# A change to a kernel

A Trainium2 kernel in raw Bass for eight cores. Each change is traced through the code before it is run; then its result is given, and at the end why.

## The inputs

From the reference program:

~~~python
kernel_name = 'mk_seq_postln_d1_jaxref_1024_e2a92d'
~~~

The reference program's inputs, by name, type and shape, before any split over the cores:

~~~text
L0_attn_x: float32 [1, 16384, 1024]
L0_attn_time_mix_k: float32 [1, 1, 1024]
L0_attn_time_mix_v: float32 [1, 1, 1024]
L0_attn_time_mix_r: float32 [1, 1, 1024]
L0_attn_time_decay: float32 [16, 64]
L0_attn_time_first: float32 [16, 64]
L0_attn_Wk: float32 [1024, 1024]
L0_attn_Wv: float32 [1024, 1024]
L0_attn_Wr: float32 [1024, 1024]
L0_attn_Wo: float32 [1024, 1024]
L0_attn_ln_g: float32 [1024]
L0_attn_ln_b: float32 [1024]
L0_ffn_gate_w: float32 [8, 1024]
L0_ffn_w_up: float32 [8, 2048, 1024]
L0_ffn_w_down: float32 [8, 1024, 2048]
L0_ffn_expert_bias: float32 [8]
~~~

## The kernel

This version passes the check below. Parts that the changes do not touch are left out, as marked.

~~~python
import contextlib
import numpy as np
import concourse.bass as bass
import concourse.mybir as mybir
from concourse.bass_utils import run_bass_kernel_spmd
F32 = mybir.dt.float32
BF16 = mybir.dt.bfloat16
I32 = mybir.dt.int32
U8 = mybir.dt.uint8
AF = mybir.ActivationFunctionType
ALU = mybir.AluOpType
AX = mybir.AxisListType
NCORES = 8
C = 1024
KC = 8
TC = 2048
WARM = 512
TT = 512
NT = 1 + TC // TT
NE = 8
HID = 2048
HC = HID // 128
LN_EPS = 1e-5
NEG = -1e30
NSUB = TC // 128
# ... lines 26 to 31 stand in the diff
ORDER = [0] + [u for i in range(1, SPLIT) for u in (i, SPLIT + i - 1)]
NLIST = len(ORDER)
assert sorted(ORDER) == list(range(NPAIR))
FIRST = [2 * _n for _n in range(NLIST + 1)]
SET = [int(u >= SPLIT) for u in ORDER]
TURN = [u - SPLIT * int(u >= SPLIT) for u in ORDER]
CST = {}
# ... lines 39 to 45 stand in the diff
CSTW = _n
class Signal:
    def __init__(self, sem, known):
        self.sem = sem
# ... lines 50 to 52 left out
    def up(self, *event, step=1):
        self.n += step
        self.found[event] = self.n
        return self.sem, step
    def at(self, *event):
# ... lines 58 to 73 stand in the diff
    xr_d = nc.dram_tensor("xr", [TC, C], F32, kind="ExternalInput").ap()
    wk_d = nc.dram_tensor("wk", [128, KC * C], F32, kind="ExternalInput").ap()
    wv_d = nc.dram_tensor("wv", [128, KC * C], F32, kind="ExternalInput").ap()
    wr_d = nc.dram_tensor("wr", [128, KC * C], F32, kind="ExternalInput").ap()
    wo_d = nc.dram_tensor("wo", [128, KC * C], F32, kind="ExternalInput").ap()
    wx_d = nc.dram_tensor("wx", [NE * 16 * 128, QE // 4], F32, kind="ExternalInput").ap()
# ... lines 80 to 86 stand in the diff
    with st:
        def sb(name, shape, dt):
            return st.enter_context(nc.sbuf_tensor(name, shape, dt))
        W8 = sb("W8", [128, NSLOT * QE * 2], U8)
        XTN = KC * (TT + 1)
        F8 = sb("F8", [128, 4 * XTN + 6 * 8192 + 4096], U8)
        CONST = sb("CONST", [128, CSTW], F32)
# ... lines 94 to 96 left out
        SMALL = sb("SMALL", [128, 96], F32)
        MASK1 = sb("MASK1", [128, NSUB * NE], BF16)
        MASK2 = sb("MASK2", [128, NSUB * NE], BF16)
        PRE = sb("PRE", [128, 32], BF16)
        CUM = sb("CUM", [128, NE], BF16)
# ... lines 102 to 109 stand in the diff
        WW2 = sb("WW2", [128, NSUB], F32)
        RT = sb("RT", [128, 320], F32)
        EX = sb("EX", [128, 112], F32)
# ... lines 113 to 120 stand in the diff
            return CONST[:, lo + a:(hi if b is None else lo + b)]
        TRI = CONSTB[:, 0:128]
        ONEB = CONSTB[:, 128:256]
        IDB = CONSTB[:, 256:384]
        IDF = c("ident")
        SL = 2 * QE
        SLOT = [W8[:, i * SL:(i + 1) * SL].bitcast(BF16) for i in range(NSLOT)]
        WKT, WVT, WRT, WOT = [w.rearrange("p (k m) -> p k m", k=KC) for w in SLOT[0:4]]
        O = W8[:, 4 * SL:4 * SL + 8192].bitcast(BF16).rearrange("p (k t) -> p k t", k=KC)
        OSQ = W8[:, 4 * SL + 8192:5 * SL].bitcast(BF16).rearrange("p (k t) -> p k t", k=KC)
        ACCG = W8[:, 4 * SL:4 * SL + 4096].bitcast(F32)
        ACCB = W8[:, 4 * SL + 4096:4 * SL + 8192].bitcast(F32)
        MEANW = W8[:, 4 * SL + 8192:4 * SL + 12288].bitcast(F32)
        ONES = W8[:, 4 * SL + 12288:4 * SL + 12800].bitcast(F32)
# ... lines 135 to 140 stand in the diff
        XT = F8[:, 0:4 * XTN].bitcast(F32).rearrange("p (k t) -> p k t", k=KC)
        MK, MV, MR = [[F8[:, 4 * XTN + (2 * i + b) * 8192:4 * XTN + (2 * i + b + 1) * 8192].bitcast(BF16)
# ... lines 143 to 154 stand in the diff
        U = [st.enter_context(nc.psum_tensor(f"U{i}", [128, 1024], F32)) for i in range(4)]
        P = [U[i // 2][:, (i % 2) * 512:(i % 2) * 512 + 512] for i in range(8)]
        PB = [p.bitcast(BF16) for p in P]
        sg = {s: Signal(st.enter_context(nc.semaphore(s)), known and known[s]) for s in SIGNALS}
# ... lines 159 to 165 stand in the diff
            return sg[name].up(*event)
        V, S, T_, G, SY = nc.vector, nc.scalar, nc.tensor, nc.gpsimd, nc.sync
        blk = st.enter_context(nc.Block())
        LAST = NT - 1
        @blk.tensor
        def _(eng):
            def wait(name, *event):
                eng.wait_ge(sg[name].sem, sg[name].at(*event))
            def project(bank, w, x, mc):
                for kc in range(KC):
                    ins = T_.matmul(P[bank], w[:, kc, mc * 128:(mc + 1) * 128], x[:, kc, :],
                                    start=(kc == 0), stop=(kc == KC - 1))
                return ins
            def gate_round(t, m, bank):
                j, half = divmod(m, 2)
                wait("a_x1", t, j)
                for i in range(4):
                    k = half * 4 + i
                    ins = T_.transpose(P[bank][:, i * 128:(i + 1) * 128],
                                       ZX[:, j, k * 128:(k + 1) * 128], IDF)
                ins.then_inc(*up("p_round", t, m))
            def logits(t, j):
                wait("a_gt", t, 2 * j + 1)
                if t > 1 and j == 0:
                    wait("a_score", t - 1)
                    wait("v_dst", t - 1, "d")
                for k in range(KC):
                    ins = T_.matmul(P[7][:, j * 8:(j + 1) * 8], GT[:, k, :],
                                    c("gate", k * 8, k * 8 + 8),
                                    start=(k == 0), stop=(k == KC - 1))
                ins.then_inc(*up("p_logit", t, j))
            def rank(t):
                wait("v_pre", t)
                wait("a_score", t)
# ... lines 200 to 211 stand in the diff
                        wait("a_k", t - 1, KC - 2 + mc)
                    if t > 1 and mc == 0:
                        wait("v_st", t - 1, "mean")
                    project(mc % 2, WKT, MK[b], mc).then_inc(*up("p_k", t, mc))
                    if mc == 0:
                        eng.wait_ge(sem["d_wv"], 16)
# ... lines 218 to 222 left out
                    if t > 1 and mc == 0:
                        wait("v_z", t - 1, 2)
# ... lines 225 to 227 left out
                            eng.wait_ge(sem["d_wr"], 16)
# ... lines 229 to 242 left out
            def stats(t):
# ... lines 244 to 246 left out
                    eng.wait_ge(sem["d_cstb"], 16)
                for j in range(4):
                    for i, src in enumerate((O, OSQ)):
                        for kc in range(KC):
                            ins = T_.matmul(P[0][:, 2 * j + i:2 * j + i + 1],
# ... lines 252 to 254 left out
            def out_proj(t):
                if t == 1:
                    wait("v_wo", KC - 1)
                for j in range(4):
                    if j >= 2:
                        wait("v_z", t, j - 2)
                    for n in range(2):
                        for kc in range(KC):
                            ins = T_.matmul(P[2 + 2 * (j % 2) + n], O[:, kc, j * 128:(j + 1) * 128],
                                            WOT[:, kc, n * 512:(n + 1) * 512],
                                            start=(kc == 0), stop=(kc == KC - 1))
                    ins.then_inc(*up("p_wo", t, j))
            attention(0)
            wait("v_acc", "b", KC - 1)
            wait("v_set", 0)
            for n in range(2):
                T_.matmul(P[4 + n], ONES, ACCG[:, n * 512:(n + 1) * 512], start=True, stop=True)
                ins = T_.matmul(P[6 + n], ONES, ACCB[:, n * 512:(n + 1) * 512],
                                start=True, stop=True)
            ins.then_inc(*up("p_setup"))
            wait("v_wo", KC - 1)
            wait("a_cvec")
            for t in range(1, NT):
                attention(t)
# ... lines 279 to 311 stand in the diff
                q = 4 * SET[n] + quarter
                eng.wait_ge(wsem[q], 64 * (TURN[n] + 1))
                return SLOT[q]
            def up_group(n):
                cols = 256
                wait("a_xt", FIRST[n + 1] - 1)
# ... lines 318 to 329 stand in the diff
                w = weights(n, 2 + half).rearrange("p (k m) -> p k m", k=HC)
                for b in range(2):
                    blk = FIRST[n] + b
# ... lines 333 to 339 stand in the diff
            for blk in range(2):
                rows_t(blk)
            for n in range(NLIST):
                up_group(n)
                for half in range(2):
                    if n + 1 < NLIST:
                        rows_t(FIRST[n + 1] + half)
                    if half == 0:
                        wait("v_h", n, HC - 1)
                    down_half(n, half)
        @blk.vector
        def _(eng):
            def wait(name, *event):
                eng.wait_ge(sg[name].sem, sg[name].at(*event))
# ... lines 354 to 400 left out
                eng.wait_ge(sem["d_wo"], 16)
# ... lines 402 to 429 left out
                V.tensor_tensor(MSQ, MEAN, MEAN, ALU.mult).then_inc(*up("v_st", t, "sq"))
                wait("v_st", t, "sq")
                V.tensor_tensor(VAR, VAR, MSQ, ALU.subtract).then_inc(*up("v_st", t, "var"))
# ... lines 433 to 445 left out
                V.tensor_scalar(mean, s_, 1.0 / C, None, ALU.mult).then_inc(*up("v_ln", t, j, "m"))
                wait("a_sq", t, j)
                wait("v_ln", t, j, "m")
                V.tensor_tensor(sq, mean, mean, ALU.mult).then_inc(*up("v_ln", t, j, "sq"))
# ... lines 450 to 452 left out
                V.tensor_tensor(var, var, sq, ALU.subtract).then_inc(*up("v_ln", t, j, "v"))
# ... lines 454 to 462 left out
            BI, EQ, PR, B2, DD, TM, TN = [RT[:, 32 * i:32 * i + 32] for i in range(1, 8)]
# ... lines 464 to 469 left out
                V.tensor_reduce(M1, by_e(src), AX.X, ALU.max).then_inc(*up("v_mask", t, n, "max"))
# ... lines 471 to 476 left out
                V.tensor_reduce(F1, by_e(PR), AX.X, ALU.max).then_inc(*up("v_mask", t, n, "first"))
# ... lines 478 to 481 left out
            def masks(t):
                q = (t - 1) * 32
                wait("a_score", t)
                V.tensor_tensor(BI, SC, c("eb"), ALU.add).then_inc(*up("v_mask", t, "b"))
                wait("v_mask", t, "b")
                top(t, BI, MASK1[:, q:q + 32], 1)
                V.scalar_tensor_tensor(B2, MASK1[:, q:q + 32], NEG, BI, ALU.mult, ALU.add
                                       ).then_inc(*up("v_mask", t, "b2"))
                wait("v_mask", t, "b2")
                top(t, B2, MASK2[:, q:q + 32], 2)
                if t > 1:
                    wait("p_rank", t - 1)
                V.tensor_tensor(BOTH[:, :], MASK1[:, q:q + 32], MASK2[:, q:q + 32], ALU.add
                                ).then_inc(*up("v_mask", t, "both"))
                V.tensor_copy(PRE[:, 0:8], CUM[:, :]).then_inc(*up("v_mask", t, "p0"))
                wait("v_mask", t, "p0")
                for j in range(1, 5):
                    dst = PRE[:, 8 * j:8 * j + 8] if j < 4 else CUM[:, :]
                    ins = V.tensor_tensor(dst, PRE[:, 8 * j - 8:8 * j], BOTH[:, 8 * j - 8:8 * j],
                                          ALU.add)
                    if j < 4:
                        ins.then_inc(*up("v_mask", t, "p", j))
                        wait("v_mask", t, "p", j)
                    else:
                        ins.then_inc(*up("v_pre", t))
                for i, (m, ww) in enumerate(((MASK1, WW1), (MASK2, WW2))):
                    V.tensor_tensor(TM, m[:, q:q + 32], SC, ALU.mult).then_inc(*up("v_mask", t, "w", i))
                    wait("v_mask", t, "w", i)
                    V.tensor_reduce(ww[:, 4 * t - 4:4 * t], by_e(TM), AX.X, ALU.add
                                    ).then_inc(*up("v_mask", t, "ww", i))
                    wait("v_mask", t, "ww", i)
            def places(t):
                q = (t - 1) * 32
                wait("p_rank", t)
# ... lines 516 to 531 stand in the diff
                mixes(0, kc, "kv")
            wait("a_dec")
            for mc in range(KC):
                chain(0, mc)
            setup()
            for t in range(1, NT):
                for mc in range(KC):
                    chain(t, mc)
# ... lines 540 to 545 stand in the diff
                zed(t, 2)
                norm1b(t, 0)
                norm1(t, 1)
                zed(t, 3)
                norm1b(t, 1)
                norm1(t, 2)
# ... lines 552 to 565 stand in the diff
            K8 = view(RT, 0, [8, 8], [1, 8])
            V.tensor_tensor(K8, view(EX, ROWS, [1, 8], [0, 8]),
                            view(CONST, CST["k256"][0], [0, 8], [1, 8]), ALU.is_gt
                            ).then_inc(*up("v_tab", "over"))
            wait("v_tab", "over")
            V.tensor_reduce(ex(PAIRS), K8, AX.X, ALU.add).then_inc(*up("v_tab", "pairs"))
            wait("v_tab", "pairs")
            V.tensor_tensor(K8, view(EX, PAIRS, [0, 8], [1, 8]),
                            view(CONST, CST["lt"][0], [8, 8], [1, 8]), ALU.mult
                            ).then_inc(*up("v_tab", "lt"))
            wait("v_tab", "lt")
            V.tensor_reduce(ex(BEFORE), K8, AX.X, ALU.add).then_inc(*up("v_tab", "before"))
            wait("v_tab", "before")
            V.tensor_tensor(view(RT, 64, [8, 2], [1, 8]), view(EX, PAIRS, [8, 2], [1, 8]),
                            view(CONST, CST["eq"][0], [0, 2], [1, 8]), ALU.mult
                            ).then_inc(*up("v_tab", "mine"))
            wait("v_tab", "mine")
            V.tensor_reduce(ex(SEL, 2), view(RT, 64, [8, 2], [1, 8]), AX.X, ALU.add
                            ).then_inc(*up("v_tab", "sel"))
            AT, LEFT, PLACE = [ex(SEL + 2 + i, 1) for i in range(3)]
            wait("v_tab", "sel")
            V.scalar_tensor_tensor(LEFT, ex(SEL, 1), -2.0, c("j"), ALU.mult, ALU.add
                                   ).then_inc(*up("v_tab", "left"))
            V.scalar_tensor_tensor(AT, ex(SEL + 1, 1), 2.0, c("j1"), ALU.mult, ALU.add
                                   ).then_inc(*up("v_tab", "at"))
            wait("v_tab", "at")
            V.scalar_tensor_tensor(PLACE, LEFT, 0.0, AT, ALU.is_lt, ALU.mult).then_inc(*up("v_tab", "place"))
# ... lines 593 to 619 stand in the diff
            def tables():
                V.scalar_tensor_tensor(ex(BASE), ex(BEFORE), 256.0, c("e2k"), ALU.mult, ALU.subtract
                                       ).then_inc(*up("v_fin", "base"))
                wait("v_fin", "base")
            def positions(a, m, d, pi):
                V.tensor_tensor(P8, view(m, 0, [8, NSUB], [1, 8]), view(EX, BASE, [0, NSUB], [1, 8]), ALU.mult
                                ).then_inc(*up("v_fin", a, "x"))
                wait("v_fin", a, "x")
                V.tensor_reduce(RT[:, 128:128 + NSUB], P8, AX.X, ALU.add).then_inc(*up("v_fin", a, "base"))
                wait("v_fin", a, "base")
                V.tensor_tensor(pi[:, :], RT[:, 128:128 + NSUB], d[:, :], ALU.add
                                ).then_inc(*up("v_fin", a, "pos"))
                wait("v_fin", a, "pos")
            def squares(n):
# ... lines 634 to 649 stand in the diff
                    rows_out(n, b)
                if n == 4:
                    tables()
                if n == 5:
                    positions("a", MASK1, D1, PI1)
                if n == 10:
                    positions("b", MASK2, D2, PI2)
                if n == 15:
                    for i, ww in enumerate((WW1, WW2)):
                        V.tensor_tensor(ww[:, :], ww[:, :], ww[:, :], ALU.mult
                                        ).then_inc(*up("v_fin", "w2", i))
            wait("v_fin", "w2", 1)
            eng.wait_ge(sem["d_x1in"], 16)
            def col(k, i):
                return LASTS[:, k * NSUB + i:k * NSUB + i + 1]
            def sum_a(i):
                eng.wait_ge(tsem[i], 32)
                V.scalar_tensor_tensor(OUT[:, i, :], YA[:, 2 * i, :], WW1[:, i:i + 1], X1L[:, i, :],
                                       ALU.mult, ALU.add).then_inc(*up("v_z1", i))
            def sum_b(i):
                wait("v_z1", i)
                V.scalar_tensor_tensor(OUT[:, i, :], YA[:, 2 * i + 1, :], WW2[:, i:i + 1], OUT[:, i, :],
                                       ALU.mult, ALU.add, accum_out=col(0, i)
                                       ).then_inc(*up("v_z2", i))
# ... lines 674 to 702 left out
        def _(eng):
            def wait(name, *event):
                eng.wait_ge(sg[name].sem, sg[name].at(*event))
# ... lines 706 to 719 left out
            def gate_copy(t, m, bank):
                half = m % 2
                wait("p_round", t, m)
                if m >= 2:
                    wait("p_logit", t, m // 2 - 1)
                elif t > 1:
                    wait("p_logit", t - 1, 3)
                S.activation(GT[:, 4 * half:4 * half + 4, :].rearrange("p k t -> p (k t)"), P[bank],
                             AF.Copy).then_inc(*up("a_gt", t, m))
# ... lines 729 to 738 left out
                    eng.wait_ge(sem["d_x1"], 16 * 4 * (t - 1))
# ... lines 740 to 750 left out
            eng.wait_ge(sem["d_cst"], 16)
# ... lines 752 to 756 left out
            for t in range(1, NT):
# ... lines 758 to 768 left out
                wait("v_st", t, "var")
                S.activation(STD, VAR, AF.Sqrt).then_inc(*up("a_root", t, "o"))
# ... lines 771 to 773 left out
                square(t, 2)
                normal(t, 1)
                square(t, 3)
# ... lines 777 to 792 stand in the diff
                wait("p_xt", blk)
# ... lines 794 to 800 stand in the diff
            for n in range(NLIST):
                for hb in range(HC):
                    relu(n, hb)
# ... lines 804 to 820 left out
        def _(eng):
            def wait(name, *event):
                eng.wait_ge(sg[name].sem, sg[name].at(*event))
            def delta(t, kc):
                if kc == 0:
                    eng.wait_ge(sem["d_x"], 16 * (t + 1))
# ... lines 827 to 832 left out
                G.tensor_tensor(D[kc % 2], XT[:, kc, 1:TT + 1], XT[:, kc, 0:TT], ALU.subtract
                                ).then_inc(*up("g_d", t, kc))
            def residual(t, j):
                eng.wait_ge(xrsem[j], 16 * t)
# ... lines 837 to 852 stand in the diff
                    m = ORDER.index(ORDER[n] - 1)
                    wait(*(("p_up", m, 7), ("p_up", m, 15), ("p_dn", m, 1, 0), ("p_dn", m, 1, 1))[quarter])
                for k in range(4):
                    col = 16 * ORDER[n] + 4 * quarter + k
                    G.indirect_dma_start(SLOT[q][:, k * 2048:(k + 1) * 2048], None, wx_d,
                                         bass.IndirectOffsetOnAxis(WIDX[:, col:col + 1], 0),
                                         bounds_check=LAST_ROW, oob_is_err=False
                                         ).then_inc(wsem[q], 16)
            def gather(n):
                for b in range(2):
                    blk = FIRST[n] + b
                    if blk >= RING:
                        wait("p_xt", blk - RING)
                    col = 2 * ORDER[n] + b
                    G.indirect_dma_start(XG[:, blk % RING, :], None, x1_d,
# ... lines 868 to 874 stand in the diff
            for kc in range(KC):
                delta(0, kc)
            G.dma_start(WRT, wr_d.rearrange("p (k m) -> p k m", k=KC)).then_inc(sem["d_wr"], 16)
            for kc in range(KC):
                delta(1, kc)
            for t in range(1, NT):
# ... lines 881 to 907 stand in the diff
                    load(n, quarter)
            wait("p_xt", NBLK - 1)
            wait("p_up", NLIST - 1, HC - 1)
# ... lines 911 to 918 stand in the diff
                                         bass.IndirectOffsetOnAxis(pi[:, i:i + 1], 0)
                                         ).then_inc(tsem[i], 16)
            for i in range(NSUB):
                eng.wait_ge(tsem[i], 32)
        @blk.sync
        def _(eng):
            def wait(name, *event):
                eng.wait_ge(sg[name].sem, sg[name].at(*event))
            def x_load(t):
                SY.dma_start(XT, xt_d[t].rearrange("p (k t) -> p k t", k=KC)).then_inc(sem["d_x"], 16)
# ... lines 929 to 937 stand in the diff
            wait("v_mixk", 1, KC - 1)
            wait("v_mixv", 1, KC - 1)
            wait("v_mixr", 1, KC - 1)
            x_load(2)
            for t in range(1, NT):
                for j in range(4):
                    if t == 1:
                        wait("v_wo", KC - 1)
                    else:
                        wait("p_round", t - 1, 2 * j + 1)
                    r = (t - 1) * TT + j * 128
                    SY.dma_start(ZX[:, j, :], xr_d[r:r + 128, :]).then_inc(xrsem[j], 16)
                if t + 2 < NT:
                    wait("v_mixr", t + 1, KC - 1)
                    x_load(t + 2)
                for j in range(4):
                    wait("a_x1b", t, j)
# ... lines 955 to 976 stand in the diff
    nc, again = build_once(counts)
    assert counts == again
    return nc
# ... lines 980 to 984 left out
def kernel(L0_attn_x, L0_attn_time_mix_k, L0_attn_time_mix_v, L0_attn_time_mix_r,
# ... lines 986 to 989 left out
    def put(name, value):
        lo, hi = CST[name]
        cst[:, lo:hi] = value
# ... lines 993 to 1001 left out
    put("b", vec(L0_attn_ln_b))
    gate = np.asarray(L0_ffn_gate_w, np.float32)
    put("gate", gate.T.reshape(KC, 128, NE).transpose(1, 0, 2).reshape(128, KC * NE))
    put("ident", np.eye(128, dtype=np.float32))
# ... lines 1006 to 1012 stand in the diff
    put("j", np.tile(np.arange(16), NE)[:, None])
    put("j1", 1 + np.tile(np.arange(16), NE)[:, None])
    put("iota1", 1 + np.arange(NBLK)[None, :])
    put("erow", np.repeat(16 * 128 * (1 + np.arange(NE)), 16)[:, None])
# ... lines 1017 to 1025 left out
    up = np.asarray(L0_ffn_w_up, np.float32).transpose(0, 2, 1)
# ... lines 1027 to 1037 left out
    for core in range(NCORES):
        lo = core * TC - (WARM + 1)
        hi = (core + 1) * TC
# ... lines 1041 to 1052 left out
~~~

## The check

Each version is built for the chip and then run in the instruction-level simulator with its race detector on. The run must end, and the outputs must be finite and agree with the reference within bounds. A version can fail by a data race, a semaphore race, a deadlock, NaN or inf, wrong values, a read of memory that it has not written, or a refusal by the build. The simulator fills memory that was never written with NaN and refuses most reads of bytes that still belong to an earlier tile. The race detector takes semaphore waits and drains, with what follows from them, as order. Queue order serves between TensorE's matmuls and transposes, except in the row-tile case below; on another engine it does not order a compute instruction's write after an earlier compute instruction's read, whatever the distance. It also counts as data races, when nothing orders them, two engines on one PSUM bank and 32-partition quadrant, reads included; two matmuls from different row tiles of one tiling mode into one bank and quadrant; and two Pool instructions in which different Q7 cores both read or both write the same 16 partitions, the cores being counted from each operand's start partition. A wait on an engine's compute instruction covers its earlier compute instructions. Most reads of SBUF or PSUM bytes last written under another tensor's name are refused, padding included.

## Change 1, to the kernel above

~~~diff
--- before.py
+++ after.py
@@ -26,6 +26,8 @@
 QE = 8192
 NSLOT = 8
 RING = 8
+NRE = 8
+NYB = 8
 NPAIR = 23
 SPLIT = 12
 NBLK = 2 * NPAIR
@@ -39,7 +41,7 @@
 _n = 0
 for _name, _w in (("tmk", 8), ("tmv", 8), ("tmr", 8), ("td", 8), ("tf", 8), ("g", 8), ("b", 8),
                   ("gate", 64), ("ident", 128), ("eb", 32), ("pri", 32), ("ebase", 32),
-                  ("token", 16), ("k256", 8), ("lt", 64), ("eq", 8), ("j", 1), ("j1", 1),
+                  ("p", 1), ("sub", 16), ("iota", 128), ("k256", 8), ("lt", 64), ("eq", 8), ("j", 1), ("j1", 1),
                   ("iota1", NBLK), ("erow", 128), ("wrow", 16), ("e2k", 8)):
     CST[_name] = (_n, _n + _w)
     _n += _w
@@ -58,16 +60,16 @@
         return self.known[event] if self.known is not None else 1
 def view(t, first, *dims, partitions=128):
     return bass.AP(t, first, [[t.shape[1], partitions], *[list(d) for d in dims]])
-SIGNALS = ("p_k", "p_v", "p_r", "p_stat", "p_wo", "p_round", "p_logit", "p_rank", "p_setup", "p_count",
+SIGNALS = ("p_k", "p_v", "p_r", "p_stat", "p_wo", "p_round", "p_logit", "p_rank", "p_setup", "p_count", "p_tok",
            "p_up", "p_dn", "p_xt",
            "a_dec", "a_k", "a_osq", "a_cvec", "a_sq", "a_root", "a_x1b", "a_x1", "a_gt", "a_score",
            "a_relu", "a_xt", "a_ss", "a_sd", "a_out",
            "v_tm", "v_mixk", "v_mixv", "v_mixr", "v_kv", "v_scan", "v_state", "v_wkv", "v_o", "v_acc",
-           "v_wo", "v_st", "v_z", "v_ln", "v_mask", "v_pre", "v_dst", "v_tab", "v_fin", "v_h", "v_yb",
+           "v_wo", "v_st", "v_z", "v_ln", "v_mask", "v_pre", "v_dst", "v_hot", "v_tok", "v_tab", "v_fin", "v_h", "v_yb",
            "v_z1", "v_z2", "v_nm", "v_set",
-           "g_d", "g_x", "g_one")
-LOADS = ("d_cst", "d_cstb", "d_pad", "d_tok", "d_wk", "d_wv", "d_wr", "d_wo", "d_x", "d_x1", "d_sc",
-         "d_xr0", "d_xr1", "d_xr2", "d_xr3", "d_x1in", "d_out", "d_y0", "d_y1", "d_y2")
+           "g_d", "g_x")
+LOADS = ("d_cst", "d_cstb", "d_pre", "d_wk", "d_wv", "d_wr", "d_wo", "d_x", "d_x1",
+         "d_xr0", "d_xr1", "d_xr2", "d_xr3", "d_x1in", "d_out", "d_y")
 def build_once(known):
     nc = bass.Bass("TRN2", target_bir_lowering=False)
     xt_d = nc.dram_tensor("xt", [NT, 128, KC * (TT + 1)], F32, kind="ExternalInput").ap()
@@ -80,7 +82,6 @@
     cst_d = nc.dram_tensor("cst", [128, CSTW], F32, kind="ExternalInput").ap()
     cstb_d = nc.dram_tensor("cstb", [128, 384], F32, kind="ExternalInput").ap()
     out_d = nc.dram_tensor("out", [TC, C], F32, kind="ExternalOutput").ap()
-    tok_d = nc.dram_tensor("tok", [NE * TC, 1], F32, kind="Internal").ap()
     x1_d = nc.dram_tensor("x1", [TC, C], BF16, kind="Internal").ap()
     y_d = nc.dram_tensor("y", [NBLK * 128, C], BF16, kind="Internal").ap()
     st = contextlib.ExitStack()
@@ -102,8 +103,10 @@
         BOTH = sb("BOTH", [128, 32], BF16)
         D1 = sb("D1", [128, NSUB], F32)
         D2 = sb("D2", [128, NSUB], F32)
-        DI1 = sb("DI1", [128, NSUB], I32)
-        DI2 = sb("DI2", [128, NSUB], I32)
+        LOI = sb("LOI", [128, 16], I32)
+        HILO = sb("HILO", [128, 16], F32)
+        TOKS = sb("TOKS", [128, 256], F32)
+        HIGH = sb("HIGH", [128, 8 * 128], BF16)
         PI1 = sb("PI1", [128, NSUB], I32)
         PI2 = sb("PI2", [128, NSUB], I32)
         WW1 = sb("WW1", [128, NSUB], F32)
@@ -113,8 +116,7 @@
         TOK = sb("TOK", [128, 128], F32)
         ONEHOT = sb("ONEHOT", [128, NBLK], F32)
         IDX = sb("IDX", [128, NBLK], I32)
-        WIDX = sb("WIDX", [128, 16 * NPAIR], I32)
-        GROUP = sb("GROUP", [128, 2 * NPAIR], F32)
+        GROUP = sb("GROUP", [128, 2 * NPAIR + 1], F32)
         LASTS = sb("LASTS", [128, 6 * NSUB], F32)
         def c(name, a=0, b=None):
             lo, hi = CST[name]
@@ -135,6 +137,7 @@
         ZX = W8[:, 5 * SL:6 * SL].bitcast(F32).rearrange("p (j c) -> p j c", j=4)
         X1B = W8[:, 6 * SL:6 * SL + 8192].bitcast(BF16).rearrange("p (n c) -> p n c", n=4)
         GT = W8[:, 6 * SL + 8192:6 * SL + 12288].bitcast(F32).rearrange("p (k t) -> p k t", k=KC)
+        LOW = W8[:, 6 * SL + 12288:7 * SL].bitcast(BF16).rearrange("p (n r) -> p n r", n=8)
         WOS = W8[:, 5 * SL:7 * SL].bitcast(F32).rearrange("p (k m) -> p k m", k=KC)
         KB, KV, A, D = [[W8[:, 7 * SL + 4096 * n + 2048 * i:7 * SL + 4096 * n + 2048 * (i + 1)].bitcast(F32)
                          for i in range(2)] for n in range(4)]
@@ -143,12 +146,14 @@
                        .rearrange("p (k t) -> p k t", k=KC) for b in range(2)] for i in range(3)]
         CV = F8[:, 4 * XTN + 49152:4 * XTN + 53248].bitcast(F32)
         XG = F8[:, 0:16384].bitcast(BF16).rearrange("p (n c) -> p n c", n=RING)
-        XTT = [F8[:, 16384 + 8192 * i:24576 + 8192 * i].bitcast(BF16).rearrange("p (k t) -> p k t", k=KC)
+        XTT = [F8[:, 16384 + 4096 * i:20480 + 4096 * i].bitcast(BF16).rearrange("p (k t) -> p k t", k=KC)
                for i in range(2)]
-        HT = F8[:, 32768:49152].bitcast(BF16).rearrange("p (k t) -> p k t", k=HC)
-        RE = [F8[:, 57344 + 1024 * i:58368 + 1024 * i].bitcast(BF16) for i in range(2)]
-        YB = [F8[:, 59392 + 2048 * i:61440 + 2048 * i].bitcast(BF16) for i in range(3)]
-        JUNK = HT.rearrange("p k t -> p (k t)")
+        HT = [F8[:, 24576 + 8192 * i:32768 + 8192 * i].bitcast(BF16).rearrange("p (k t) -> p k t", k=HC)
+              for i in range(2)]
+        RE = [F8[:, 40960 + 512 * i:41472 + 512 * i].bitcast(BF16) for i in range(NRE)]
+        YB = [F8[:, 45056 + 2048 * i:47104 + 2048 * i].bitcast(BF16) for i in range(NYB)]
+        WIDX = F8[:, 61440:61440 + 64 * NPAIR].bitcast(I32)
+        JUNK = F8[:, 40960:45056].bitcast(BF16)
         YA = W8[:, 4 * SL:8 * SL].bitcast(BF16).rearrange("p (n c) -> p n c", n=2 * NSUB)
         X1L = F8[:, 0:32768].bitcast(BF16).rearrange("p (n c) -> p n c", n=NSUB)
         OUT = W8[:, 0:4 * SL].bitcast(F32).rearrange("p (n c) -> p n c", n=NSUB)
@@ -159,7 +164,7 @@
         sem = {s: st.enter_context(nc.semaphore(s)) for s in LOADS}
         wsem = [st.enter_context(nc.semaphore(f"w{i}")) for i in range(NSLOT)]
         gsem = [st.enter_context(nc.semaphore(f"rows{s}")) for s in range(RING)]
-        ysem = [sem["d_y0"], sem["d_y1"], sem["d_y2"]]
+        ysem = [st.enter_context(nc.semaphore(f"y{i}")) for i in range(NYB)]
         tsem = [st.enter_context(nc.semaphore(f"ya{i}")) for i in range(NSUB)]
         xrsem = [sem["d_xr0"], sem["d_xr1"], sem["d_xr2"], sem["d_xr3"]]
         def up(name, *event):
@@ -200,12 +205,20 @@
                 T_.matmul(P[7][:, 64:96], TRI, BOTH[:, :], start=True, stop=False)
                 T_.matmul(P[7][:, 64:96], ONEB, PRE[:, :], start=False, stop=True
                           ).then_inc(*up("p_rank", t))
+            def tokens(t):
+                wait("v_hot", t, "s")
+                for i in range(8):
+                    ins = T_.matmul(P[1][:, 0:256], HIGH[:, i * 128:(i + 1) * 128], LOW[:, i, :],
+                                    start=(i == 0), stop=(i == 7))
+                ins.then_inc(*up("p_tok", t))
             def attention(t):
                 b = t % 2
                 for mc in range(KC):
                     if mc == 0:
                         eng.wait_ge(sem["d_wk"], 16)
                         wait("v_mixk", t, KC - 1)
+                    if t > 3 and mc == 1:
+                        wait("v_tok", t - 3)
                     if mc >= 2:
                         wait("a_k", t, mc - 2)
                     elif t > 0:
@@ -279,33 +292,40 @@
                 if t > 1:
                     logits(t - 1, 3)
                 stats(t)
+                if t > 2:
+                    tokens(t - 2)
                 out_proj(t)
             rank(LAST - 1)
             for m in range(8):
-                bank = (0, 1, 6)[m % 3]
+                bank = (0, 2, 6)[m % 3]
                 if m >= 3:
                     wait("a_gt", LAST, m - 3)
+                elif bank == 2:
+                    wait("v_z", LAST, 2)
                 elif bank == 0:
                     wait("v_st", LAST, "mean")
                 gate_round(LAST, m, bank)
                 if m in (3, 5, 7):
                     logits(LAST, m // 2 - 1)
             logits(LAST, 3)
+            tokens(LAST - 1)
             rank(LAST)
             T_.matmul(P[6][:, 0:8], ONEB, CUM[:, :], start=True, stop=True
                       ).then_inc(*up("p_count", 0))
+            wait("v_tok", LAST - 1)
+            tokens(LAST)
             wait("v_tab", "hot")
             T_.matmul(P[6][:, 16:16 + NBLK], c("erow"), ONEHOT[:, :], start=True, stop=True
                       ).then_inc(*up("p_count", 1))
-            eng.wait_ge(sem["d_tok"], 16)
+            wait("v_tab", "tok")
             T_.matmul(P[0][:, 64:64 + NBLK], TOK[:, :], ONEHOT[:, :], start=True, stop=True
                       ).then_inc(*up("p_count", 2))
             def rows_t(blk):
                 eng.wait_ge(gsem[blk % RING], 16 * (blk // RING + 1))
-                if blk >= 2:
-                    wait("a_xt", blk - 2)
+                if blk >= 1:
+                    wait("a_xt", blk - 1)
                 for k in range(KC):
-                    ins = T_.transpose(PB[2 + blk % 2][:, k * 128:(k + 1) * 128],
+                    ins = T_.transpose(PB[3][:, k * 128:(k + 1) * 128],
                                        XG[:, blk % RING, k * 128:(k + 1) * 128], IDB)
                 ins.then_inc(*up("p_xt", blk))
             def weights(n, quarter):
@@ -318,12 +338,12 @@
                 for hb in range(HC):
                     if hb % 8 == 0:
                         w = weights(n, hb // 8).rearrange("p (k m) -> p k m", k=KC)
-                    if hb >= 2:
-                        wait("a_relu", n, hb - 2)
+                    if hb >= 3:
+                        wait("a_relu", n, hb - 3)
                     elif n > 0:
-                        wait("a_relu", n - 1, HC - 2 + hb)
+                        wait("a_relu", n - 1, HC - 3 + hb)
                     for k in range(KC):
-                        ins = T_.matmul(P[hb % 2][:, 0:cols], w[:, k, (hb % 8) * 128:(hb % 8 + 1) * 128],
+                        ins = T_.matmul(P[(HC * n + hb) % 3][:, 0:cols], w[:, k, (hb % 8) * 128:(hb % 8 + 1) * 128],
                                         XTT[n % 2][:, k, 0:cols], start=(k == 0), stop=(k == KC - 1))
                     ins.then_inc(*up("p_up", n, hb))
             def down_half(n, half):
@@ -333,7 +353,7 @@
                     if half == 0 and blk >= 2:
                         wait("v_yb", blk - 2)
                     for k in range(HC):
-                        ins = T_.matmul(P[4 + 2 * (blk % 2) + half], HT[:, k, b * 128:(b + 1) * 128],
+                        ins = T_.matmul(P[4 + 2 * (blk % 2) + half], HT[n % 2][:, k, b * 128:(b + 1) * 128],
                                         w[:, k, :], start=(k == 0), stop=(k == HC - 1))
                     ins.then_inc(*up("p_dn", n, b, half))
             wait("v_tab", "idx")
@@ -516,16 +536,52 @@
                 V.tensor_tensor(DD, U[3][:, 512 + 64:512 + 96], c("ebase"), ALU.add
                                 ).then_inc(*up("v_dst", t, "d"))
                 wait("v_dst", t, "d")
-                for i, (m, d, di, tmp) in enumerate(((MASK1, D1, DI1, TM), (MASK2, D2, DI2, TN))):
+                for i, (m, d, tmp) in enumerate(((MASK1, D1, TM), (MASK2, D2, TN))):
                     V.tensor_tensor(tmp, m[:, q:q + 32], DD, ALU.mult).then_inc(*up("v_dst", t, "m", i))
                     wait("v_dst", t, "m", i)
                     V.tensor_reduce(d[:, 4 * t - 4:4 * t], by_e(tmp), AX.X, ALU.add
                                     ).then_inc(*up("v_dst", t, "s", i))
+                for i, d in enumerate((D1, D2)):
                     wait("v_dst", t, "s", i)
-                    V.tensor_copy(di[:, 4 * t - 4:4 * t], d[:, 4 * t - 4:4 * t]
+                    V.tensor_copy(LOI[:, 4 * i:4 * i + 4], d[:, 4 * t - 4:4 * t]
                                   ).then_inc(*up("v_dst", t, "i", i))
+                wait("v_dst", t, "i", 1)
+                V.tensor_scalar(LOI[:, 8:16], LOI[:, 0:8], 127, None, ALU.bitwise_and
+                                ).then_inc(*up("v_dst", t, "and"))
+                wait("v_dst", t, "and")
+                V.tensor_copy(HILO[:, 0:8], LOI[:, 8:16]).then_inc(*up("v_dst", t, "lo"))
+                wait("v_dst", t, "lo")
+                for i, d in enumerate((D1, D2)):
+                    V.tensor_tensor(HILO[:, 8 + 4 * i:12 + 4 * i], d[:, 4 * t - 4:4 * t],
+                                    HILO[:, 4 * i:4 * i + 4], ALU.subtract).then_inc(*up("v_dst", t, "hi", i))
+                iota = view(CONST, CST["iota"][0], [0, 8], [1, 128])
+                if t > 1:
+                    wait("p_tok", t - 1)
+                V.tensor_tensor(LOW[:, :, 128:256], iota, view(HILO, 0, [1, 8], [0, 128]), ALU.is_equal
+                                ).then_inc(*up("v_hot", t, "lo"))
+                wait("v_dst", t, "hi", 1)
+                V.scalar_tensor_tensor(view(HIGH, 0, [128, 8], [1, 128]), iota, 128.0,
+                                       view(HILO, 8, [1, 8], [0, 128]), ALU.mult, ALU.is_equal
+                                       ).then_inc(*up("v_hot", t, "hi"))
+                wait("v_hot", t, "lo")
+                V.tensor_scalar(LOW[:, :, 0:128], LOW[:, :, 128:256], c("p"), None, ALU.mult
+                                ).then_inc(*up("v_hot", t, "p"))
+                wait("v_hot", t, "p")
+                for i in range(2):
+                    V.tensor_tensor(LOW[:, 4 * i:4 * i + 4, 128:256], LOW[:, 4 * i:4 * i + 4, 128:256],
+                                    view(CONST, CST["sub"][0] + 4 * t - 4, [1, 4], [0, 128]), ALU.mult
+                                    ).then_inc(*up("v_hot", t, "s") if i else up("v_hot", t, "s0"))
+            def add_tokens(t):
+                wait("p_tok", t)
+                if t == 1:
+                    V.tensor_copy(TOKS[:, :], P[1][:, 0:256]).then_inc(*up("v_tok", t))
+                else:
+                    wait("v_tok", t - 1)
+                    V.tensor_tensor(TOKS[:, :], TOKS[:, :], P[1][:, 0:256], ALU.add
+                                    ).then_inc(*up("v_tok", t))
             V.memset(ONES, 1.0).then_inc(*up("v_set", 0))
             V.memset(CUM[:, :], 0.0).then_inc(*up("v_set", 1))
+            V.memset(GROUP[:, 0:1], 2048.0).then_inc(*up("v_set", 2))
             wait("v_set", 1)
             eng.wait_ge(sem["d_cst"], 16)
             for kc in range(KC):
@@ -540,6 +596,10 @@
                     if mc == 1 and t > 2:
                         places(t - 2)
                 norm0(t)
+                if t > 1:
+                    masks(t - 1)
+                if t > 2:
+                    add_tokens(t - 2)
                 zed(t, 0)
                 zed(t, 1)
                 norm1(t, 0)
@@ -552,14 +612,14 @@
                 norm1b(t, 2)
                 norm1(t, 3)
                 norm1b(t, 3)
-                if t > 1:
-                    masks(t - 1)
             places(LAST - 1)
             masks(LAST)
+            add_tokens(LAST - 1)
             wait("v_pre", LAST)
             ROWS, PAIRS, BEFORE, BASE, SEL = 0, 8, 16, 24, 32
             def ex(first, n=8):
                 return EX[:, first:first + n]
+            places(LAST)
             wait("p_count", 0)
             V.tensor_copy(ex(ROWS), P[6][:, 0:8]).then_inc(*up("v_tab", "n"))
             wait("v_tab", "n")
@@ -593,27 +653,27 @@
             wait("v_tab", "place")
             V.tensor_scalar(ONEHOT[:, :], c("iota1"), PLACE, None, ALU.is_equal
                             ).then_inc(*up("v_tab", "hot"))
-            places(LAST)
             wait("p_count", 1)
-            FROM, SKIP = GROUP[:, 0:NPAIR], GROUP[:, NPAIR:2 * NPAIR]
+            FROM, SKIP = GROUP[:, 1:NPAIR + 1], GROUP[:, NPAIR + 1:2 * NPAIR + 1]
             V.tensor_copy(FROM, view(U[3], 16, [2, NPAIR])).then_inc(*up("v_tab", "from"))
             wait("v_tab", "from")
             V.tensor_scalar(SKIP, FROM, 0.0, None, ALU.is_equal).then_inc(*up("v_tab", "empty"))
-            V.tensor_tensor(RT[:, 1:NPAIR], GROUP[:, 1:NPAIR], GROUP[:, 0:NPAIR - 1], ALU.is_equal
+            V.tensor_tensor(RT[:, 0:NPAIR], FROM, GROUP[:, 0:NPAIR], ALU.is_equal
                             ).then_inc(*up("v_tab", "again"))
             wait("v_tab", "again")
-            V.tensor_tensor(SKIP[:, 1:NPAIR], SKIP[:, 1:NPAIR], RT[:, 1:NPAIR], ALU.add
-                            ).then_inc(*up("v_tab", "skip"))
-            BOTH_FIRST = view(GROUP, 0, [SPLIT, 2])
-            V.tensor_scalar(BOTH_FIRST, BOTH_FIRST, 2048.0, None, ALU.max).then_inc(*up("v_tab", "first"))
+            V.tensor_tensor(SKIP, SKIP, RT[:, 0:NPAIR], ALU.add).then_inc(*up("v_tab", "skip"))
             wait("v_tab", "skip")
-            V.memset(view(GROUP, NPAIR, [SPLIT, 2]), 0.0).then_inc(*up("v_tab", "always"))
+            V.memset(SKIP[:, SPLIT:SPLIT + 1], 0.0).then_inc(*up("v_tab", "always"))
             wait("v_tab", "always")
             V.scalar_tensor_tensor(FROM, SKIP, 65536.0, FROM, ALU.mult, ALU.add).then_inc(*up("v_tab", "row"))
             wait("v_tab", "row")
-            V.tensor_tensor(view(WIDX, 0, [16, NPAIR], [1, 16]), view(GROUP, 0, [1, NPAIR], [0, 16]),
+            V.tensor_tensor(WIDX.rearrange("p (n k) -> p n k", k=16), view(GROUP, 1, [1, NPAIR], [0, 16]),
                             view(CONST, CST["wrow"][0], [0, NPAIR], [1, 16]), ALU.add
                             ).then_inc(*up("v_tab", "widx"))
+            add_tokens(LAST)
+            wait("v_tok", LAST)
+            V.scalar_tensor_tensor(TOK[:, :], TOKS[:, 128:256], 128.0, TOKS[:, 0:128], ALU.mult, ALU.add
+                                   ).then_inc(*up("v_tab", "tok"))
             wait("p_count", 2)
             V.tensor_copy(IDX[:, :], P[0][:, 64:64 + NBLK]).then_inc(*up("v_tab", "idx"))
             P8 = view(RT, 0, [8, NSUB], [1, 8])
@@ -634,16 +694,16 @@
                 cols = 256
                 for hb in range(HC):
                     wait("a_relu", n, hb)
-                    if n > 0 and hb == 0:
-                        wait("p_dn", n - 1, 1, 1)
-                    V.tensor_tensor(HT[:, hb, 0:cols], RE[hb % 2][:, 0:cols], RE[hb % 2][:, 0:cols], ALU.mult
+                    if n > 1 and hb == 0:
+                        wait("p_dn", n - 2, 1, 1)
+                    V.tensor_tensor(HT[n % 2][:, hb, 0:cols], RE[hb % NRE], RE[hb % NRE], ALU.mult
                                     ).then_inc(*up("v_h", n, hb))
             def rows_out(n, b):
                 blk = FIRST[n] + b
                 wait("p_dn", n, b, 1)
-                if blk >= 3:
-                    eng.wait_ge(ysem[blk % 3], 16 * (blk // 3))
-                V.tensor_copy(YB[blk % 3], U[2 + blk % 2][:, :]).then_inc(*up("v_yb", blk))
+                if blk >= NYB:
+                    eng.wait_ge(ysem[blk % NYB], 16 * (blk // NYB))
+                V.tensor_copy(YB[blk % NYB], U[2 + blk % 2][:, :]).then_inc(*up("v_yb", blk))
             for n in range(NLIST):
                 squares(n)
                 for b in range(2):
@@ -777,16 +837,18 @@
                 normal(t, 2)
                 normal(t, 3)
             for m in range(8):
-                gate_copy(LAST, m, (0, 1, 6)[m % 3])
+                gate_copy(LAST, m, (0, 2, 6)[m % 3])
+                if m == 4:
+                    S.activation(SMALL[:, 80:81], SMALL[:, 32:33], AF.Sigmoid)
             score(LAST)
             def relu(n, hb):
                 cols = 256
                 wait("p_up", n, hb)
-                if hb >= 2:
-                    wait("v_h", n, hb - 2)
+                if hb >= NRE:
+                    wait("v_h", n, hb - NRE)
                 elif n > 0:
-                    wait("v_h", n - 1, HC - 2 + hb)
-                S.activation(RE[hb % 2][:, 0:cols], P[hb % 2][:, 0:cols], AF.Relu
+                    wait("v_h", n - 1, HC - NRE + hb)
+                S.activation(RE[hb % NRE], P[(HC * n + hb) % 3][:, 0:cols], AF.Relu
                              ).then_inc(*up("a_relu", n, hb))
             def rows_t(n, b):
                 blk = FIRST[n] + b
@@ -794,7 +856,7 @@
                 if n >= 2 and b == 0:
                     wait("p_up", n - 2, HC - 1)
                 S.activation(XTT[n % 2][:, :, b * 128:(b + 1) * 128],
-                             PB[2 + blk % 2].rearrange("p (k t) -> p k t", k=KC), AF.Copy
+                             PB[3].rearrange("p (k t) -> p k t", k=KC), AF.Copy
                              ).then_inc(*up("a_xt", blk))
             for b in range(2):
                 rows_t(0, b)
@@ -837,16 +899,10 @@
                 if t == 1 and j == 0:
                     wait("a_cvec")
                 G.tensor_tensor(ZX[:, j, :], ZX[:, j, :], CV, ALU.add).then_inc(*up("g_x", t, j))
-            def scatter(t):
-                if t == 1:
-                    eng.wait_ge(sem["d_pad"], 16)
-                for j in range(4):
-                    n = 4 * t - 4 + j
-                    for i, di in enumerate((DI1, DI2)):
-                        wait("v_dst", t, "i", i)
-                        G.indirect_dma_start(tok_d, bass.IndirectOffsetOnAxis(di[:, n:n + 1], 0),
-                                             c("token", n, n + 1), None
-                                             ).then_inc(sem["d_sc"], 16)
+            def preload(quarter):
+                G.dma_start(SLOT[quarter].rearrange("p (k c) -> p k c", k=4),
+                            wx_d[512 * quarter:512 * quarter + 512, :].rearrange("(k p) c -> p k c", p=128)
+                            ).then_inc(sem["d_pre"], 16)
             def load(n, quarter):
                 q = 4 * SET[n] + quarter
                 if TURN[n] > 0:
@@ -868,7 +924,6 @@
                                          bass.IndirectOffsetOnAxis(IDX[:, col:col + 1], 0)
                                          ).then_inc(gsem[blk % RING], 16)
             LAST_ROW = G.to_reg(NE * 16 * 128 - 1)
-            G.memset(TOK[:, :], 0.0).then_inc(*up("g_one"))
             G.dma_start(CONSTB[:, :], cstb_d).then_inc(sem["d_cstb"], 16)
             G.dma_start(WKT, wk_d.rearrange("p (k m) -> p k m", k=KC)).then_inc(sem["d_wk"], 16)
             G.dma_start(WVT, wv_d.rearrange("p (k m) -> p k m", k=KC)).then_inc(sem["d_wv"], 16)
@@ -881,27 +936,32 @@
                 for kc in range(KC):
                     if t + 1 < NT:
                         delta(t + 1, kc)
-                if t > 2:
-                    scatter(t - 2)
                 for j in range(4):
                     residual(t, j)
-            scatter(LAST - 1)
-            scatter(LAST)
+            wait("p_r", LAST, KC - 1)
+            for quarter in range(3):
+                preload(quarter)
+            wait("p_wo", LAST, 3)
+            preload(3)
+            eng.wait_ge(sem["d_pre"], 64)
             wait("v_tab", "widx")
-            wait("p_wo", LAST, 3)
             load(0, 0)
             wait("v_tab", "idx")
             eng.wait_ge(sem["d_x1"], 16 * 16)
             gather(0)
             load(0, 1)
+            gather(1)
             load(0, 2)
             load(0, 3)
-            gather(1)
-            for quarter in range(4):
-                load(2, quarter)
+            load(2, 0)
+            load(1, 0)
+            load(1, 1)
+            load(2, 1)
+            load(1, 2)
+            load(1, 3)
+            load(2, 2)
+            load(2, 3)
             gather(2)
-            for quarter in range(4):
-                load(1, quarter)
             for n in range(3, NLIST):
                 gather(n)
                 for quarter in range(4):
@@ -911,8 +971,8 @@
             G.dma_start(X1L, x1_d.rearrange("(n p) c -> p n c", p=128)).then_inc(sem["d_x1in"], 16)
             wait("p_dn", NLIST - 1, 1, 1)
             wait("v_fin", "b", "pos")
-            for i in range(3):
-                eng.wait_ge(ysem[i], 16 * len(range(i, NBLK, 3)))
+            for i in range(NYB):
+                eng.wait_ge(ysem[i], 16 * len(range(i, NBLK, NYB)))
             for i in range(NSUB):
                 for k, pi in enumerate((PI1, PI2)):
                     G.indirect_dma_start(YA[:, 2 * i + k, :], None, y_d,
@@ -929,9 +989,6 @@
             SY.dma_start(CONST[:, :], cst_d).then_inc(sem["d_cst"], 16)
             x_load(0)
             SY.dma_start(WOS, wo_d.rearrange("p (k m) -> p k m", k=KC)).then_inc(sem["d_wo"], 16)
-            wait("g_one")
-            SY.dma_start(tok_d.rearrange("(p n) o -> p (n o)", p=128), TOK[:, :]
-                         ).then_inc(sem["d_pad"], 16)
             wait("v_mixk", 0, KC - 1)
             wait("v_mixv", 0, KC - 1)
             x_load(1)
@@ -955,22 +1012,18 @@
                     r = (t - 1) * TT + j * 128
                     SY.dma_start(x1_d[r:r + 128, :], X1B[:, j, :]
                                  ).then_inc(sem["d_x1"], 16)
-            eng.wait_ge(sem["d_pad"], 16)
-            eng.wait_ge(sem["d_sc"], 16 * 32)
-            SY.dma_start(TOK[:, :], tok_d.rearrange("(p n) o -> p (n o)", p=128)
-                         ).then_inc(sem["d_tok"], 16)
             for n in range(NLIST):
                 for b in range(2):
                     blk, place = FIRST[n] + b, 2 * ORDER[n] + b
                     wait("v_yb", blk)
-                    SY.dma_start(y_d[place * 128:(place + 1) * 128, :], YB[blk % 3]
-                                 ).then_inc(ysem[blk % 3], 16)
+                    SY.dma_start(y_d[place * 128:(place + 1) * 128, :], YB[blk % NYB]
+                                 ).then_inc(ysem[blk % NYB], 16)
             for i in range(NSUB):
                 wait("a_out", i)
                 SY.dma_start(out_d[i * 128:(i + 1) * 128, :], OUT[:, i, :]).then_inc(sem["d_out"], 16)
             eng.wait_ge(sem["d_out"], 16 * NSUB)
-            for i in range(3):
-                eng.wait_ge(ysem[i], 16 * len(range(i, NBLK, 3)))
+            for i in range(NYB):
+                eng.wait_ge(ysem[i], 16 * len(range(i, NBLK, NYB)))
     return nc, {s: sg[s].found for s in SIGNALS}
 def build_nc():
     _, counts = build_once(None)
@@ -1006,7 +1059,9 @@
     put("eb", np.tile(np.asarray(L0_ffn_expert_bias, np.float32).reshape(1, NE), (1, 4)))
     put("pri", np.tile(NE - np.arange(NE), 4)[None, :])
     put("ebase", np.tile(TC * np.arange(NE), 4)[None, :])
-    put("token", 128 * np.arange(NSUB)[None, :] + np.arange(128)[:, None])
+    put("p", np.arange(128)[:, None])
+    put("sub", np.arange(NSUB)[None, :])
+    put("iota", np.arange(128)[None, :])
     put("k256", 256 * np.arange(8)[None, :])
     put("lt", np.tril(np.ones((NE, NE)), -1).reshape(1, -1))
     put("eq", np.repeat(np.eye(NE), 16, axis=0))
~~~

### Trace

1. Hunks, in order.
 - Constants: NRE = NYB = 8; "token" gives way to "p", "sub", "iota".
 - Signals: p_tok, v_hot, v_tok added, g_one removed; d_pad, d_tok, d_sc, d_y0..2 removed, d_pre added. DRAM tok removed.
 - SBUF: DI1, DI2, WIDX removed as tensors; LOI, HILO, TOKS, HIGH added; GROUP one column wider. LOW lies in W8 slot 6.
 - F8: XTT 2x4096 bytes, HT two halves, RE 8x512, YB 8x2048, WIDX at 61440, JUNK on RE.
 - TensorE: tokens() in P[1]; last gate rounds on (0,2,6); rows_t in bank 3; up banks rotate over 3; HT[n % 2].
 - VectorE: places builds one-hots, add_tokens, masks moved, GROUP logic.
 - ScalarE: gate banks, one extra Sigmoid, RE depth 8.
 - Pool and sync: scatter removed, preload added, loads reordered, eight Y semaphores.

2. Space. W8 131072 + F8 69664 = 200736 bytes of about 212992, leaving 12256. CSTW is 769, so CONST is 3076; CONSTB 768; SMALL 384; masks, PRE, CUM and BOTH 656; D 128; LOI and HILO 128; TOKS 1024; HIGH 2048; PI and WW 256; RT 1280; EX 448; TOK 512; ONEHOT, IDX and GROUP 556; LASTS 384. The sum is 11648, 608 short of the room. Lines 94 to 96 are left out, so whether any other tensor stands there is not known; no refusal is shown.

3. LOW: 6*SL+12288 to 7*SL is 4096 bytes, 8x256 bf16, after GT's end. Pool's load(2,2) overwrites slot 6. Could tokens(LAST) still read LOW? Pool waits `wait("v_tab", "idx")`, which follows p_count 2, which TensorE issues after "tok", which follows v_tok(LAST) and so p_tok(LAST). Ordered.

4. LOW rewritten by places(t): `wait("p_tok", t - 1)` stands before it for t = 2, 3, 4; HIGH is written after it too. LOI is int32 and bitwise_and takes 127; HILO converts to fp32 before the subtraction. TensorE waits the last "s" increment, a later VectorE instruction than the HIGH write, and a wait covers earlier ones. Legal and ordered.

5. P[1]: tokens(1) runs after attention(3) and stats(3), tokens(2) after attention(4) and stats(4), tokens(3) and tokens(4) at the end. attention(4) at mc 1 waits v_tok(1). Before tokens(4), `wait("v_tok", LAST - 1)`. The first up_group use of bank 1 comes after "idx", hence after v_tok(4). The banks of the gate rounds inside attention are in left-out lines. The last rounds avoid bank 1: m = 1 uses bank 2 after v_z(LAST, 2), m = 4 after a_gt(LAST, 1), m = 2 bank 6.

6. Deadlock. masks(t-1) after norm0(t) needs a_score(t-1), whose logits(t-1, 3) TensorE issues before stats(t). places(LAST) needs rank(LAST), which needs masks(LAST) (v_pre) and a_score; both stand earlier on VectorE. tokens(LAST-1) needs only places(LAST-1). tokens(LAST) needs add_tokens(LAST-1), placed before places(LAST). No cycle in the printed lines.

7. Removed waits. g_one, d_pad, d_sc and d_tok leave with their blocks; "tok" now gates the TOK matmul and VectorE writes every column of TOK. No dangling wait is seen.

8. Preload. Slots 0..2 after p_r(4,7), slot 3 after p_wo(4,3); the cast is issued from GpSimd, as required. load(0, ·) follows `wait_ge(sem["d_pre"], 64)`, the full count of four DMAs. GROUP column 0 is 2048, the row code of expert 0, so pair 0 is skipped exactly when expert 0 is in place. The removed clamp matters only if pair 0 or 12 is empty; 4096 assignments in pairs of 256 give at least 16 filled pairs, packed from 0. Closed.

9. Loads. load(1, 0) waits p_up(0,7); load(1,3) waits p_dn(0,1,1). Group 0 needs loads (0,0..3) and gathers 0 and 1, all queued before. gather(2) comes last but rows_t(4) runs after up_group(1). No stall.

10. Rings. relu(n, hb) for hb < 8 waits v_h(n-1, 8+hb), the previous user of RE[hb]. Up banks: (16n+hb) % 3; n = 1, hb = 0 waits a_relu(0,13), and indices 13 and 16 share bank 1. Bank 3: rows_t(blk) waits a_xt(blk-1). HT[n % 2] waits p_dn(n-2,1,1). YB waits 16*(blk//8) on its own semaphore. All match.

11. WIDX at 61440..62912 lies in MR[1] (57376..65568), last read by TensorE at t = 3; VectorE writes it after p_count(1). Same tensor name, ordered. JUNK (4096 bytes) lies on RE, whose readers are VectorE's own squares.

12. F8 at the end. X1L is `F8[:, 0:32768]`, unchanged. The old HT began at 32768 and did not meet it. The new HT[0] is 24576..32768 and HT[1] 32768..40960. So X1L now covers XG, both XTT and all of HT[0]. Which half does the last group use? ORDER has 1 + 2*11 = 23 entries, the last n is 22, and 22 % 2 = 0: HT[0].

13. The X1L load on Pool: `wait("p_xt", NBLK - 1)`, `wait("p_up", NLIST - 1, HC - 1)`, then `G.dma_start(X1L, ...)`, and only afterwards `wait("p_dn", NLIST - 1, 1, 1)`. p_up(22,15) says TensorE has finished reading XTT and the up weights. After it ScalarE still runs relu(22,15), VectorE writes HT[0][:, 15, :] with v_h(22,15), and TensorE then runs down_half(22,0) and down_half(22,1), reading all of HT[0].

14. Does anything else order them? The hidden lines 909 and 910 are printed, and the diff's last Pool hunk starts at the X1L line, so no wait lies between. The waits of Pool before it are on p_xt, p_up and earlier loads; none follows v_h(22, ·) or p_dn(22, ·). X1L rows 12 to 15 (bytes 24576..32768) are therefore written by the DMA with no order against VectorE's write of HT[0] and TensorE's reads. The Trainium skill (SBUF) says DMA and engine ports do not hold each other, so only a semaphore could order this.

15. The Sigmoid into SMALL[:, 80:81] carries no increment; the other uses of SMALL are in left-out lines, so nothing is concluded.

16. Weighing. Space stays unsettled, the end of step 2 being tight; the slot reuse, PSUM rotation and semaphores hold. The fault of steps 12 to 14 exists on every schedule: the last group's HT[0] is overwritten by the X1L load with no wait on its readers. Wrong values would be its consequence, but the race detector should meet the unordered accesses first. The forecast is a data race.

Verdict before the run: it fails with a data race (chance of passing: 4 in 100).

### Result

The version failed with a data race.

~~~text
RaceCondition: Single-core race (core 0)
WRITE(F8) without proper synchronization with prior op WRITE(F8) which is DVE instruction #1043, but this WRITE is only synchronized with DVE instructions through #1042. The current op is SDMA packets on SWDGE queue 0 (qPoolDynamic) engines 0,1,2,3,4,5,6,7,8,9,10,11,12,13,14,15 (#422 on engine 0).
Prior Instruction I-9658 : DVE TensorTensor out=[dt.bfloat16@F8_set+13568:[[34832, 128], [1, 256]]] in=[dt.bfloat16@F8_set+21760:[[34832, 128], [1, 256]], dt.bfloat16@F8_set+21760:[[34832, 128], [1, 256]]] op=AluOpType.mult  update:S[v_h]++1
Current Instruction I-12417 :  PL DMACopy out=[dt.bfloat16@F8_set:[[34832, 128], [1024, 16], [1, 1024]]] in=[dt.bfloat16@x1_set:[[1024, 128], [131072, 16], [1, 1024]]] queue=qPoolDynamic mode=Copy oob_is_err=True cce_op=AluOpType.bypass single_packet=False ant_dge_precooked=False  update:S[d_x1in]+=16
~~~

## Trying a fix

Steps 12 to 14 found it. DVE #1043 writes element 13568, byte 27136: HT[0] row 5, v_h(22,5). Through p_up(22,15), relu(22,12) and v_h(22,4), Pool knows only #1042. The X1L load must follow p_dn(22,1,1), which covers HT[0]'s writes and reads.

~~~diff
--- before.py
+++ after.py
@@ -969,6 +969,6 @@
             wait("p_xt", NBLK - 1)
             wait("p_up", NLIST - 1, HC - 1)
+            wait("p_dn", NLIST - 1, 1, 1)
             G.dma_start(X1L, x1_d.rearrange("(n p) c -> p n c", p=128)).then_inc(sem["d_x1in"], 16)
-            wait("p_dn", NLIST - 1, 1, 1)
             wait("v_fin", "b", "pos")
             for i in range(NYB):
~~~

p_dn(22,1,1) is the last TensorE increment of the group; TensorE has then waited v_h(22,15), so every HT[0] write and read precedes the load. VectorE waits d_x1in only after its loop, so no cycle arises, and no count or space changes. The risk left is a fault that this one hid in the final sums or in left-out users of JUNK, now on RE, or wrong values. That risk looks small. Chance of passing: 86 in 100.

The patched version passed the check.

The run confirms that the load, placed after the group's last down matmul, meets nothing unordered, and that the hidden fault the forecast feared did not appear; the patched version was not run on a chip. The patch cures the fault. "The X1L load must follow" holds for the load as one DMA: only its rows 12 to 15 lie on HT[0]. In a split load, rows 0 to 11 could still be issued before the wait, beside that group's down matmuls.

## Why change 1 failed

The rule is the check's: a DMA may overwrite bytes that compute engines wrote or read only when semaphore waits or drains, with what follows from them, order it after those engines' last writes and reads of those bytes. Before the change disjoint bytes, not a wait, kept X1L and HT apart, so the early load was safe. A chip could be harmed too (not run): the Trainium skill (SBUF) says DMA and engine accesses do not hold each other, so x1 could replace HT values before the matmuls.

The trace in hindsight. The forecast was right. Steps 12 to 14 decided it, and the patched version bears them out by moving the load alone.
Step 14 is false in "none follows v_h(22, ·)": p_up(22,15) follows v_h(22,4) through a_relu(22,12). Step 13 names only "HT[0][:, 15, :]", while hb 5 to 15 are open.
Step 6 is false in "both stand earlier on VectorE": a_score comes from ScalarE, whose block calls `score(LAST)`.
The runs settle step 2's space doubt, since a program was built and simulated. Steps 5, 6 and 15 rested partly on left-out lines; the pass of the patched version shows no fault there.

To carry over. When a buffer inside a shared byte array is moved or double-buffered, intersect its new range with every alias of that array, and check that the alias's first write to the shared bytes is ordered after the buffer's last writes and reads of them.
